# Reordering of the gated FFN-to-second-attention pipeline: weight mixing, GELU and the B+8-step loops on the scalar, vector and tensor engines

A Trainium2 kernel in raw Bass, reviewed for correctness before it was run.

## The reference

~~~python
import numpy as np
import jax
import jax.numpy as jnp
def _softmax(x, axis=-1):
    return jax.nn.softmax(x, axis=axis)
def _gelu(x):
    return jax.nn.gelu(x, approximate=True)
def _silu(x):
    return jax.nn.silu(x)
def _sigmoid(x):
    return jax.nn.sigmoid(x)
def _layernorm(x, axis=-1, eps=1e-05):
    m = jnp.mean(x, axis=axis, keepdims=True)
    v = jnp.var(x, axis=axis, keepdims=True)
    return (x - m) / jnp.sqrt(v + eps)
def _scatter_add(tgt, idx, src, axis=0):
    return tgt.at[idx].add(src)
def _segment_sum(src, seg, n):
    return jax.ops.segment_sum(src, seg, n)
kernel_name = 'mk_flamingo_gated_d2_seqx_r8_8a50b4'
def setup_inputs(seed: int=0):
    np.random.seed(seed)
    _w = jnp.asarray
    def _rec_inputs():
        import jax
        import jax.numpy as jnp
        _rk = jax.random.key(seed)
        x = 0.0002417 + 0.9998 * jax.random.normal(jax.random.fold_in(_rk, 1), (8, 128, 128), jnp.float32)
        _lenS = 128 - jax.random.randint(jax.random.fold_in(_rk, 7), (8,), 0, max(1, 128 // 4) + 1, jnp.int32)
        _lenS2 = 128 - jax.random.randint(jax.random.fold_in(_rk, 8), (8,), 0, max(1, 128 // 4) + 1, jnp.int32)
        _ctx_1024P = jax.random.normal(jax.random.fold_in(_rk, 11), (8, 16, 128), jnp.float32)
        _ctx_1024c = jax.random.dirichlet(jax.random.fold_in(_rk, 511), 0.3 * jnp.ones((16,), jnp.float32), (8, 128))
        _ctx_1024t = jnp.einsum('bsk,bkd->bsd', _ctx_1024c, _ctx_1024P)
        _ctx_1024t = _ctx_1024t * jax.lax.rsqrt(jnp.mean(jnp.square(_ctx_1024t)) + 1e-12) * 0.953939
        ctx_1024 = 7.22013e-05 + 1.00017 * (_ctx_1024t + 0.3 * jax.random.normal(jax.random.fold_in(_rk, 611), (8, 128, 128), jnp.float32))
        _validS = jnp.arange(128)[None, :] < _lenS[:, None]
        _validS2 = jnp.arange(128)[None, :] < _lenS2[:, None]
        _causal = jnp.tril(jnp.ones((128, 128), dtype=bool))
        mask_Bx1xSxS2_ik1 = jnp.where(jnp.broadcast_to(_validS2[:, None, None, :], (8, 1, 128, 128)), 1, 0).astype(jnp.int32)
        mask_BxS2_if1 = jnp.where(jnp.ones((8, 128), dtype=bool), 1, 0).astype(jnp.int32)
        _g = jax.random.normal(jax.random.fold_in(_rk, 9001), (2, 2), jnp.float32)
        _g = jnp.sign(_g) * jnp.maximum(jnp.abs(_g), 1.0) + (_g == 0) * 1.0
        g_xattn = _g[0]
        g_ffn = _g[1]
        return (x, ctx_1024, mask_Bx1xSxS2_ik1, mask_BxS2_if1, g_xattn, g_ffn)
    x, ctx_1024, mask_Bx1xSxS2_ik1, mask_BxS2_if1, g_xattn, g_ffn = _rec_inputs()
    def _L0_xattn_setup():
        import jax, jax.numpy as jnp
        import numpy as np
        HEADS = 16
        EMBED = 128
        HEAD_DIM = EMBED // HEADS
        key = jax.random.key(seed)
        ks = jax.random.split(key, 6)
        N, S, E = (4, 256, EMBED)
        return {'value': jax.random.normal(ks[0], (N, S, E), dtype=jnp.float32), 'key': jax.random.normal(ks[1], (N, S, E), dtype=jnp.float32), 'query': jax.random.normal(ks[2], (N, S, E), dtype=jnp.float32), 'mask': jax.random.randint(ks[3], (N, 1, S, S), 0, 2, dtype=jnp.int32), 'w_out': jax.random.normal(ks[4], (E, E), dtype=jnp.float32) * E ** (-0.5), 'b_out': jax.random.normal(ks[5], (E,), dtype=jnp.float32) * 0.01}
    _L0_xattn_all = _L0_xattn_setup()
    _L0_xattn_in = {k: v for k, v in _L0_xattn_all.items() if k in ('w_out', 'b_out')}
    del _L0_xattn_all
    def _L0_ffn_setup():
        import jax, jax.numpy as jnp
        import numpy as np
        B, S, H, F, E = (8, 256, 128, 512, 8)
        INIT_LAMBDA = 0.2
        key = jax.random.key(seed)
        ks = jax.random.split(key, 12)
        std = 0.02
        return {'hidden_states': jax.random.normal(ks[0], (B, S, H), jnp.float32), 'gate_w1': jax.random.normal(ks[1], (H, H), jnp.float32) * 0.01, 'gate_b1': jnp.zeros((H,), jnp.float32), 'gate_w2': jax.random.normal(ks[2], (E, H), jnp.float32) * 0.01, 'gate_b2': jnp.full((E,), INIT_LAMBDA, jnp.float32), 'W1': jax.random.normal(ks[3], (F, H), jnp.float32) * std, 'b1': jax.random.normal(ks[4], (F,), jnp.float32) * std, 'W2': jax.random.normal(ks[5], (H, F), jnp.float32) * std, 'b2': jax.random.normal(ks[6], (H,), jnp.float32) * std, 'TW1': jax.random.normal(ks[7], (E, F, H), jnp.float32) * std, 'Tb1': jax.random.normal(ks[8], (E, F), jnp.float32) * std, 'TW2': jax.random.normal(ks[9], (E, H, F), jnp.float32) * std, 'Tb2': jax.random.normal(ks[10], (E, H), jnp.float32) * std}
    _L0_ffn_all = _L0_ffn_setup()
    _L0_ffn_in = {k: v for k, v in _L0_ffn_all.items() if k in ('gate_w1', 'gate_b1', 'gate_w2', 'gate_b2', 'W1', 'b1', 'W2', 'b2', 'TW1', 'Tb1', 'TW2', 'Tb2')}
    del _L0_ffn_all
    def _L1_xattn_setup():
        import jax, jax.numpy as jnp
        import numpy as np
        M_DIM = 128
        H_DIM = 128
        NEG = -1000000000.0
        key = jax.random.key(seed)
        ks = jax.random.split(key, 9)
        B, S = (4, 256)
        q = jax.random.normal(ks[0], (B, S, M_DIM), dtype=jnp.float32)
        k = jax.random.normal(ks[1], (B, S, M_DIM), dtype=jnp.float32)
        v = jax.random.normal(ks[2], (B, S, M_DIM), dtype=jnp.float32)
        attention_mask = jnp.ones((B, S), dtype=jnp.int32)
        sc = 1.0 / np.sqrt(M_DIM)
        Wq_w = jax.random.normal(ks[3], (H_DIM, M_DIM), dtype=jnp.float32) * sc
        Wq_b = jnp.zeros((H_DIM,), dtype=jnp.float32)
        Wk_w = jax.random.normal(ks[4], (H_DIM, M_DIM), dtype=jnp.float32) * sc
        Wk_b = jnp.zeros((H_DIM,), dtype=jnp.float32)
        Wv_w = jax.random.normal(ks[5], (H_DIM, M_DIM), dtype=jnp.float32) * sc
        Wv_b = jnp.zeros((H_DIM,), dtype=jnp.float32)
        return {'q': q, 'k': k, 'v': v, 'attention_mask': attention_mask, 'Wq_w': Wq_w, 'Wq_b': Wq_b, 'Wk_w': Wk_w, 'Wk_b': Wk_b, 'Wv_w': Wv_w, 'Wv_b': Wv_b}
    _L1_xattn_all = _L1_xattn_setup()
    _L1_xattn_in = {k: v for k, v in _L1_xattn_all.items() if k in ('Wq_w', 'Wq_b', 'Wk_w', 'Wk_b', 'Wv_w', 'Wv_b')}
    del _L1_xattn_all
    def _L1_ffn_setup():
        import jax, jax.numpy as jnp
        import numpy as np
        E = 16
        H = 128
        F = 256
        TOP_K = 1
        B, S = (2, 128)
        key = jax.random.key(seed)
        ks = jax.random.split(key, 7)
        s = 0.02
        return {'hidden_states': jax.random.normal(ks[0], (B, S, H), jnp.float32), 'w_router': jax.random.normal(ks[1], (E, H), jnp.float32) * s, 'gate_up_proj': jax.random.normal(ks[2], (E, H, 2 * F), jnp.float32) * s, 'down_proj': jax.random.normal(ks[3], (E, F, H), jnp.float32) * s, 'w_gate': jax.random.normal(ks[4], (F, H), jnp.float32) * s, 'w_up': jax.random.normal(ks[5], (F, H), jnp.float32) * s, 'w_down': jax.random.normal(ks[6], (H, F), jnp.float32) * s}
    _L1_ffn_all = _L1_ffn_setup()
    _L1_ffn_in = {k: v for k, v in _L1_ffn_all.items() if k in ('w_router', 'gate_up_proj', 'down_proj', 'w_gate', 'w_up', 'w_down')}
    del _L1_ffn_all
    return {'x': x, 'ctx_1024': ctx_1024, 'mask_Bx1xSxS2_ik1': mask_Bx1xSxS2_ik1, 'mask_BxS2_if1': mask_BxS2_if1, 'g_xattn': g_xattn, 'g_ffn': g_ffn, 'L0_xattn_w_out': _L0_xattn_in['w_out'], 'L0_xattn_b_out': _L0_xattn_in['b_out'], 'L0_ffn_gate_w1': _L0_ffn_in['gate_w1'], 'L0_ffn_gate_b1': _L0_ffn_in['gate_b1'], 'L0_ffn_gate_w2': _L0_ffn_in['gate_w2'], 'L0_ffn_gate_b2': _L0_ffn_in['gate_b2'], 'L0_ffn_W1': _L0_ffn_in['W1'], 'L0_ffn_b1': _L0_ffn_in['b1'], 'L0_ffn_W2': _L0_ffn_in['W2'], 'L0_ffn_b2': _L0_ffn_in['b2'], 'L0_ffn_TW1': _L0_ffn_in['TW1'], 'L0_ffn_Tb1': _L0_ffn_in['Tb1'], 'L0_ffn_TW2': _L0_ffn_in['TW2'], 'L0_ffn_Tb2': _L0_ffn_in['Tb2'], 'L1_xattn_Wq_w': _L1_xattn_in['Wq_w'], 'L1_xattn_Wq_b': _L1_xattn_in['Wq_b'], 'L1_xattn_Wk_w': _L1_xattn_in['Wk_w'], 'L1_xattn_Wk_b': _L1_xattn_in['Wk_b'], 'L1_xattn_Wv_w': _L1_xattn_in['Wv_w'], 'L1_xattn_Wv_b': _L1_xattn_in['Wv_b'], 'L1_ffn_w_router': _L1_ffn_in['w_router'], 'L1_ffn_gate_up_proj': _L1_ffn_in['gate_up_proj'], 'L1_ffn_down_proj': _L1_ffn_in['down_proj'], 'L1_ffn_w_gate': _L1_ffn_in['w_gate'], 'L1_ffn_w_up': _L1_ffn_in['w_up'], 'L1_ffn_w_down': _L1_ffn_in['w_down']}
def reference(x, ctx_1024, mask_Bx1xSxS2_ik1, mask_BxS2_if1, g_xattn, g_ffn, L0_xattn_w_out, L0_xattn_b_out, L0_ffn_gate_w1, L0_ffn_gate_b1, L0_ffn_gate_w2, L0_ffn_gate_b2, L0_ffn_W1, L0_ffn_b1, L0_ffn_W2, L0_ffn_b2, L0_ffn_TW1, L0_ffn_Tb1, L0_ffn_TW2, L0_ffn_Tb2, L1_xattn_Wq_w, L1_xattn_Wq_b, L1_xattn_Wk_w, L1_xattn_Wk_b, L1_xattn_Wv_w, L1_xattn_Wv_b, L1_ffn_w_router, L1_ffn_gate_up_proj, L1_ffn_down_proj, L1_ffn_w_gate, L1_ffn_w_up, L1_ffn_w_down):
    import jax
    import jax.numpy as jnp
    def _L0_xattn_ref(value, key, query, mask, w_out, b_out):
        import jax, jax.numpy as jnp
        import numpy as np
        HEADS = 16
        EMBED = 128
        HEAD_DIM = EMBED // HEADS
        N, Q, E = query.shape
        K = key.shape[1]
        H, D = (HEADS, HEAD_DIM)
        q = query.reshape(N, Q, H, D)
        k = key.reshape(N, K, H, D)
        v = value.reshape(N, K, H, D)
        energy = jnp.einsum('nqhd,nkhd->nhqk', q, k)
        energy = jnp.where(mask == 0, jnp.float32(-1e+22), energy)
        attn = jax.nn.softmax(energy / jnp.sqrt(jnp.float32(E)), axis=-1)
        out = jnp.einsum('nhqk,nkhd->nqhd', attn, v).reshape(N, Q, H * D)
        return out @ w_out.T + b_out
    def _L0_ffn_ref(hidden_states, gate_w1, gate_b1, gate_w2, gate_b2, W1, b1, W2, b2, TW1, Tb1, TW2, Tb2):
        import jax, jax.numpy as jnp
        import numpy as np
        B, S, H, F, E = (8, 256, 128, 512, 8)
        INIT_LAMBDA = 0.2
        x = hidden_states
        h = jax.nn.relu(jnp.einsum('bsh,oh->bso', x, gate_w1) + gate_b1)
        g = jnp.einsum('bso,eo->bse', h, gate_w2) + gate_b2
        g = g.mean(axis=1)
        mW1 = W1 + jnp.einsum('be,efh->bfh', g, TW1)
        mb1 = b1 + g @ Tb1
        mW2 = W2 + jnp.einsum('be,ehf->bhf', g, TW2)
        mb2 = b2 + g @ Tb2
        u = jax.nn.gelu(jnp.einsum('bsh,bfh->bsf', x, mW1) + mb1[:, None, :])
        out = jnp.einsum('bsf,bhf->bsh', u, mW2) + mb2[:, None, :]
        return out
    def _L1_xattn_ref(q, k, v, attention_mask, Wq_w, Wq_b, Wk_w, Wk_b, Wv_w, Wv_b):
        import jax, jax.numpy as jnp
        import numpy as np
        M_DIM = 128
        H_DIM = 128
        NEG = -1000000000.0
        qh = jnp.einsum('bsm,hm->bsh', q, Wq_w) + Wq_b
        kh = jnp.einsum('bsm,hm->bsh', k, Wk_w) + Wk_b
        vh = jnp.einsum('bsm,hm->bsh', v, Wv_w) + Wv_b
        scores = jnp.einsum('bqh,bkh->bqk', qh, kh) / jnp.sqrt(jnp.float32(H_DIM))
        pad = attention_mask.astype(bool)[:, None, :]
        scores = jnp.where(pad, scores, NEG)
        Sq, Sk = (scores.shape[1], scores.shape[2])
        causal = jnp.tril(jnp.ones((Sq, Sk), dtype=bool))
        scores = jnp.where(causal[None, :, :], scores, NEG)
        attn = jax.nn.softmax(scores, axis=-1)
        out = jnp.einsum('bqk,bkh->bqh', attn, vh)
        return out
    def _L1_ffn_ref(hidden_states, w_router, gate_up_proj, down_proj, w_gate, w_up, w_down):
        import jax, jax.numpy as jnp
        import numpy as np
        E = 16
        H = 128
        F = 256
        TOP_K = 1
        B, S = (2, 128)
        b, s, h = hidden_states.shape
        x = hidden_states.reshape(-1, h)
        logits = x @ w_router.T
        _, top_idx = jax.lax.top_k(logits, TOP_K)
        mask = jax.nn.one_hot(top_idx, E, dtype=logits.dtype).sum(axis=1)
        scores = jax.nn.sigmoid(logits) * mask
        masked_inputs = scores.T[:, :, None] * x[None, :, :]
        gate_up = jnp.einsum('eth,ehf->etf', masked_inputs, gate_up_proj)
        gate, up = jnp.split(gate_up, 2, axis=-1)
        expert_out = jnp.einsum('etf,efh->eth', up * jax.nn.silu(gate), down_proj)
        shared = jax.nn.silu(x @ w_gate.T) * (x @ w_up.T) @ w_down.T
        out = shared + expert_out.sum(axis=0)
        return out.reshape(b, s, h)
    x = x + jnp.tanh(g_xattn[0]) * _L0_xattn_ref(ctx_1024, ctx_1024, _layernorm(x, axis=-1), mask_Bx1xSxS2_ik1, L0_xattn_w_out, L0_xattn_b_out)
    x = x + jnp.tanh(g_ffn[0]) * _L0_ffn_ref(_layernorm(x, axis=-1), L0_ffn_gate_w1, L0_ffn_gate_b1, L0_ffn_gate_w2, L0_ffn_gate_b2, L0_ffn_W1, L0_ffn_b1, L0_ffn_W2, L0_ffn_b2, L0_ffn_TW1, L0_ffn_Tb1, L0_ffn_TW2, L0_ffn_Tb2)
    x = x + jnp.tanh(g_xattn[1]) * _L1_xattn_ref(_layernorm(x, axis=-1), ctx_1024, ctx_1024, mask_BxS2_if1, L1_xattn_Wq_w, L1_xattn_Wq_b, L1_xattn_Wk_w, L1_xattn_Wk_b, L1_xattn_Wv_w, L1_xattn_Wv_b)
    x = x + jnp.tanh(g_ffn[1]) * _L1_ffn_ref(_layernorm(x, axis=-1), L1_ffn_w_router, L1_ffn_gate_up_proj, L1_ffn_down_proj, L1_ffn_w_gate, L1_ffn_w_up, L1_ffn_w_down)
    return x
_drawn_inputs = setup_inputs
def setup_inputs(seed=0):
    import zlib
    import numpy as np
    out = dict(_drawn_inputs(seed))
    spreads = {'g_ffn': (-1.0, 0.6),
     'L0_ffn_gate_b1': (0.0, 0.8),
     'L0_ffn_gate_b2': (0.20000000298023224, 0.6),
     'L1_xattn_Wq_b': (0.0, 0.336),
     'L1_xattn_Wk_b': (0.0, 0.8),
     'L1_xattn_Wv_b': (0.0, 0.1)}
    factors = {'L0_xattn_b_out': 7.454,
     'L0_ffn_gate_w1': 8.0,
     'L0_ffn_gate_w2': 8.0,
     'L0_ffn_b1': 8.0,
     'L0_ffn_b2': 4.071,
     'L0_ffn_Tb1': 8.0,
     'L0_ffn_Tb2': 8.0,
     'L1_ffn_w_router': 8.0,
     'L1_ffn_gate_up_proj': 8.0,
     'L1_ffn_down_proj': 8.0,
     'L1_ffn_w_gate': 8.0,
     'L1_ffn_w_up': 8.0,
     'L1_ffn_w_down': 8.0}
    for name, (base, spread) in spreads.items():
        noise = np.random.default_rng([zlib.crc32(name.encode()), seed]).standard_normal(out[name].shape)
        drawn = base * np.exp(spread * noise) if base else spread * noise
        out[name] = jnp.asarray(drawn.astype(out[name].dtype))
    for name, factor in factors.items():
        out[name] = (out[name] * factor).astype(out[name].dtype)
    return out
~~~

## The kernel before

This version passed the check below.

Parts that the change does not touch are left out, as marked.

~~~python
from contextlib import ExitStack
import concourse.bass as bass
from concourse import mybir
ALU = mybir.AluOpType
ACT = mybir.ActivationFunctionType
F32 = mybir.dt.float32
BF16 = mybir.dt.bfloat16
I32 = mybir.dt.int32
U32 = mybir.dt.uint32
X = mybir.AxisListType.X
P = 128
MASKED_L0 = -1.0e22
MASKED_L1 = -1.0e30
EPS = 1e-5
LN_EXP_SET = "natural_log_exp_and_others"
NO_TOKEN = 1 << 20
def flamingo_gated_blocks(nc, a, out):
    B, S, D = a["x"].shape
    HEADS = 16
    HD = D // HEADS
    E0, F0, _ = a["L0_ffn_TW1"].shape
    FC = F0 // P
    RO = P // E0
# ... lines 24 to 27 left out
    SCALE = float(D) ** -0.5
    HG = 4
    UB = HEADS // HG
    UNITS = UB * B
    TILES = B * S // P + E1 - 1
    MIN_PAIRS = B * S // P // 2
    LOADED = TILES + 1
    ROW = D + 1
    ctx = ExitStack()
    with ctx:
        def sb(name, shape, dt=F32):
            return ctx.enter_context(nc.sbuf_tensor(name, shape, dt))
        bank = [ctx.enter_context(nc.psum_tensor(f"bank{i}", [P, 512], F32)) for i in range(8)]
        token_rows = nc.dram_tensor("token_rows", (B, S, D), F32, kind="Internal").ap()
        sorted_rows = nc.dram_tensor("sorted_rows", (LOADED * P, ROW), F32, kind="Internal").ap()
# ... lines 43 to 117 left out
        den1 = sb("den1", [P, B])
        rden1 = sb("rden1", [P, B])
        logit_max = sb("logit_max", [P, B])
        score = sb("score", [P, B])
# ... lines 122 to 145 left out
        LOADS = [(0, 2), (2, 5), (5, LOADED)]
# ... lines 147 to 149 left out
        names = """gates_loaded x_loaded0 x_loaded1 c_loaded0 c_loaded1 mask_loaded0 mask_loaded1 w_loaded small_loaded tw1_loaded tw2_loaded experts_loaded
# ... lines 151 to 156 left out
            projected x1_made xn2_made xn2_T xn2_T_out gate_hidden gate_summed
            gate_out g_made g_spread g_mixed mb1_made g_rows_made mixed mixed_out hidden gelu_made ffn_out x2_made
            var3_ready rstd3_ready xn3_made xn3_T xn3_T_out q_ready q_out scores1 max1_made probs1 probs1_T probs1_T_out
            attn1 x3_made var4_ready rstd4_ready xn4_made xn4_T xn4_T_out
            logits logit_max_made exp_made one_hot_made ranks slots_made tiles_made rows_scaled rows_filled rows_sorted
            shared_hidden shared_silu shared_act shared_out acc_made
            tiles_loaded0 tiles_loaded1 tiles_loaded2 tile_copied tile_T tile_T_out tile_hidden tile_silu tile_act act_T_ready act_T_out
            tile_y y_ready last_scattered scatter_begun routed_loaded0 routed_loaded1 out_made out_stored y_scattered0 y_scattered1""".split()
        sem = {n: ctx.enter_context(nc.semaphore(n)) for n in names}
# ... lines 166 to 173 left out
        END = UNITS + 9
        GROUPS = [(-1, "cT", 0, 0, "s"), (-1, "cT", 1, 2, "s"), (-1, "xn", 0, 1, "v"),
# ... lines 176 to 179 left out
        W_GROUPS = [(0, 2), (2, 4), (4, 8), (8, 12), (12, 16), (16, 19)]
# ... lines 181 to 188 left out
        def chain_row(step, offset):
            b, r = divmod(step - offset, UB)
            return b if r == 0 and 0 <= b < B else None
        STEPS = END
        @block.sync
        def _(sp):
            def load(dst, src, s, **kw):
                sp.dma_start(dst, src, **kw).then_inc(sem[s], 16)
            for h in range(2):
                rows = slice(4 * h, 4 * h + 4)
                load(x[:, rows, :], a["x"][rows].rearrange("b s d -> s b d"), f"x_loaded{h}")
                if h == 0:
# ... lines 201 to 250 left out
        def _(pool):
# ... lines 252 to 273 left out
            def make_keys(b):
                pool.wait_ge(*pre_emptied("cT", b // 4))
                if b >= 2:
                    pool.wait_ge(sem["scores"], UB * (b - 1))
                n = HG if b == 0 else HEADS
                for h in range(0, HEADS, n):
                    pool.tensor_tensor(keys[b % 2][:, h:h + n, :], cT[:, b:b + 1, :].to_broadcast([P, n, P]),
                                       head_of[:, h:h + n].unsqueeze(2).to_broadcast([P, n, P]), ALU.mult
                                       ).then_inc(sem["keys_made"], 1)
            pool.wait_ge(sem["heads_made"], 1)
# ... lines 284 to 290 left out
            pool.wait_ge(*pre_emptied("w", 0))
            pool.tensor_scalar(w_t[:, WO, :], w_t[:, WO, :], tgate[:, 0:1], None, ALU.mult).then_inc(sem["wout_scaled"], 1)
            pool.wait_ge(sem["small_loaded"], 11 * 16)
            step(pool.tensor_scalar(b_out[:], b_out[:], tgate[:, 0:1], None, ALU.mult))
            pool.tensor_scalar(b_q[:], b_q[:], SCALE, None, ALU.mult).then_inc(sem["bq_scaled"], 1)
            pool.wait_ge(sem["xn_written"], B)
            pool.tensor_tensor(x[:], x[:], b_out[:, :].unsqueeze(1).to_broadcast([P, B, D]), ALU.add
                               ).then_inc(sem["x_plus_bout"], 1)
            make_vals(2)
# ... lines 300 to 327 left out
            pool.wait_ge(*pre_emptied("v", 1))
            pool.tensor_scalar(vh[:], vh[:], tgate[:, 1:2], None, ALU.mult).then_inc(sem["vh_scaled"], 1)
            pool.wait_ge(sem["g_made"], 1)
            pool.wait_ge(sem["consts_made"], 3)
# ... lines 332 to 358 left out
        def _(act):
            A = nc.scalar.activation
            steps = [0]
            def step(i):
                steps[0] += 1
                i.then_inc(sem["scalar_step"], 1)
                act.wait_ge(sem["scalar_step"], steps[0])
            def inv_std(n, rows, done):
                step(A(var_ln[:, rows], mv[:, n, rows, 1], ACT.Ln, bias=eps[:, 0:1]))
                A(rstd[:, n, rows], var_ln[:, rows], ACT.Exp, scale=-0.5).then_inc(sem[done], 1)
            act.dma_start(gates[:, 0:2], as_row(a["g_xattn"]).partition_broadcast(P)).then_inc(sem["gates_loaded"], 16)
            act.dma_start(gates[:, 2:4], as_row(a["g_ffn"]).partition_broadcast(P)).then_inc(sem["gates_loaded"], 16)
            act.dma_start(c[:, 0:4, :], a["ctx_1024"][0:4].rearrange("b s d -> s b d")).then_inc(sem["c_loaded0"], 16)
            act.wait_ge(sem["gates_loaded"], 32)
            A(tgate[:], gates[:], ACT.Tanh).then_inc(sem["tanh_made"], 1)
            nc.scalar.preload_act_table_set(LN_EXP_SET)
            def empty_groups(s):
                for n, what, j, at, e in groups_at(s, "s"):
                    act.wait_ge(sem["pre_ready"], n + 1)
                    if what == "k":
                        act.wait_ge(sem["small_loaded"], 11 * 16)
                        i = A(kT[:, 4 * j:4 * j + 4, :], in_bank(at), ACT.Identity, bias=b_k[:, 0:1])
                    elif what == "cT":
                        i = A(cT[:, 4 * j:4 * j + 4, :], in_bank(at), ACT.Copy)
                    else:
                        lo, hi = W_GROUPS[j]
                        i = A(w_t[:, lo:hi, :], in_bank(at, hi - lo), ACT.Copy)
                    i.then_inc(sem["pre_out_s"], 1)
            def first_inv_std(h):
                act.wait_ge(sem["var_ready"], h + 1)
                inv_std(0, slice(4 * h, 4 * h + 4), "rstd_ready")
            act.wait_ge(sem["eps_made"], 1)
            first_inv_std(0)
            empty_groups(-1)
            for s in range(STEPS):
# ... lines 394 to 401 left out
                if s < UNITS:
# ... lines 403 to 405 left out
                    for h in range(HG):
                        i = A(probs[s % 3][:, h, :], bank[s % 3][:, h * P:(h + 1) * P], ACT.Exp,
                              bias=neg_max[:, s, h:h + 1])
                    i.then_inc(sem["probs_made"], 1)
                b = chain_row(s, 2 * UB - 2)
                if b is not None:
                    act.wait_ge(sem["heads_out"], UB * (b + 1))
                    if b >= 1:
                        act.wait_ge(sem["heads_back"], b)
                    A(o_headsT[:], in_bank(5 + b % 2), ACT.Copy).then_inc(sem["heads_T_out"], 1)
                b = chain_row(s, 2 * UB)
                if b is not None:
                    act.wait_ge(sem["var_ready"], b + 3)
                    inv_std(1, slice(b, b + 1), "rstd_ready")
                b = chain_row(s, 2 * UB + 2)
                if b is not None:
                    act.wait_ge(sem["gate_hidden"], b + 1)
                    A(relu_out[:], bank[7][:, P:2 * P], ACT.Relu, bias=b_g1[:, 0:1], accum_out=h_sum[:, b:b + 1]
                      ).then_inc(sem["gate_summed"], 1)
                    act.wait_ge(sem["gate_summed"], b + 1)
                if s == 0:
                    first_inv_std(1)
                empty_groups(s)
            act.wait_ge(sem["gate_out"], 1)
            A(gT[:], bank[2][0:E0, 0:B], ACT.Identity, scale=1.0 / S, bias=b_g2[:, 0:1]).then_inc(sem["g_made"], 1)
            empty_groups(END)
            empty_groups(END + 1)
            act.wait_ge(sem["mb1_made"], 1)
            for b in range(B):
                act.wait_ge(sem["hidden"], b + 1)
                for f in range(FC):
                    i = A(uT[:, b, f, :], bank[b % 2][:, f * P:(f + 1) * P], ACT.Gelu_apprx_tanh, bias=mb1[:, f, b:b + 1])
                i.then_inc(sem["gelu_made"], 1)
            nc.scalar.preload_act_table_set(LN_EXP_SET)
            act.wait_ge(sem["bq_scaled"], 1)
            for s in range(B + 8):
                if 2 <= s < B + 2:
                    b = s - 2
                    act.wait_ge(sem["xn3_T"], b + 1)
                    A(xnT[:, b, :], bank[2 + b % 2][:, 0:P], ACT.Copy).then_inc(sem["xn3_T_out"], 1)
                if 7 <= s < B + 7:
                    b = s - 7
                    act.wait_ge(sem["xn4_T"], b + 1)
                    A(xnT[:, b, :], bank[7][:, 0:P], ACT.Copy).then_inc(sem["xn4_T_out"], 1)
                if 5 <= s < B + 5:
                    b = s - 5
                    act.wait_ge(sem["var4_ready"], b + 1)
                    inv_std(3, slice(b, b + 1), "rstd4_ready")
                if s < B:
                    act.wait_ge(sem["var3_ready"], s + 1)
                    inv_std(2, slice(s, s + 1), "rstd3_ready")
                if 3 <= s < B + 3:
                    b = s - 3
                    act.wait_ge(sem["max1_made"], b + 1)
                    A(p1[:, b, :], bank[4 + b % 2][:, 0:P], ACT.Exp, bias=neg_max1[:, b:b + 1],
                      accum_out=den1[:, b:b + 1]).then_inc(sem["probs1"], 1)
                if 4 <= s < B + 4:
                    b = s - 4
                    act.wait_ge(sem["probs1_T"], b + 1)
                    if b >= 2:
                        act.wait_ge(sem["attn1"], b - 1)
                    A(p1T[b % 2][:], bank[6][:, 0:P], ACT.Copy).then_inc(sem["probs1_T_out"], 1)
                if 2 <= s < B + 2:
                    b = s - 2
                    act.wait_ge(sem["q_ready"], b + 1)
                    if b >= 2:
                        act.wait_ge(sem["scores1"], b - 1)
                    A(q1T[b % 2][:], bank[2 + b % 2][:, P:2 * P], ACT.Identity, scale=SCALE, bias=b_q[:, 0:1]
                      ).then_inc(sem["q_out"], 1)
            act.wait_ge(sem["logit_max_made"], 1)
            A(score[:], logit_max[:], ACT.Exp, scale=-1.0).then_inc(sem["exp_made"], 1)
            for i in range(4):
                act.wait_ge(sem["shared_hidden"], 2 * i + 1)
                if i >= 2:
                    act.wait_ge(sem["shared_act"], i - 1)
                A(silu_sh[i % 2], bank[3 + 2 * (i % 2)][:], ACT.Silu).then_inc(sem["shared_silu"], 1)
            act.wait_ge(sem["tiles_made"], 1)
            inner = act.value_load(inner_i[0:1, 0:1], min_val=MIN_PAIRS - 1, max_val=TILES // 2 - 1)
            def tile_T_out(k, t):
                act.wait_ge(sem["tile_T"], t + 1)
                A(xs_T[k % 2], bank[k % 2][:, 0:P], ACT.Copy).then_inc(sem["tile_T_out"], 1)
            def tile_copy(k, t):
                A(xs_in[k % 2][:], sorted_in[:, bass.ds(t, 1), 0:D].rearrange("p a d -> p (a d)"), ACT.Copy
                  ).then_inc(sem["tile_copied"], 1)
            def tile_silu(k, t):
                act.wait_ge(sem["tile_hidden"], t + 1)
                A(silu_g[k % 2], bank[2 + k % 2][:, 0:F1], ACT.Silu).then_inc(sem["tile_silu"], 1)
            def pair(i):
                for k in (0, 1):
                    t = 2 * i + k
                    tile_T_out(k + 3, t + 3)
                    tile_copy(k + 4, t + 4)
                    tile_silu(k + 2, t + 2)
            act.wait_ge(sem["tiles_loaded0"], 16)
# ... lines 500 to 515 left out
        def _(v):
            steps = [0]
            def step(i):
                steps[0] += 1
                i.then_inc(sem["vector_step"], 1)
                v.wait_ge(sem["vector_step"], steps[0])
            def row_stats(n, b):
                step(v.bn_stats(stats[:, b, :], x[:, b, :]))
                return v.bn_aggr(mv[:, n, b, :], stats[:, b, :])
            def normed(n, b, done):
                v.tensor_scalar(xn[:, b, :], x[:, b, :], mv[:, n, b, 0:1], rstd[:, n, b:b + 1],
                                ALU.subtract, ALU.mult).then_inc(sem[done], 1)
            v.wait_ge(sem["ident_made"], 1)
            v.tensor_reduce(head_of[:], ident[:, :].rearrange("p (h d) -> p h d", d=HD), X, ALU.add
                            ).then_inc(sem["heads_made"], 1)
            v.tensor_reduce(same_row[:], ident[:, :].rearrange("p (e r) -> p r e", r=RO), X, ALU.add
                            ).then_inc(sem["vector_step"], 1)
            step(v.tensor_copy(spread[:, :].rearrange("p (e r) -> p e r", r=RO),
# ... lines 534 to 544 left out
            def make_mask(h):
                rows = slice(4 * h, 4 * h + 4)
                v.wait_ge(sem[f"mask_loaded{h}"], 16)
                v.tensor_scalar(mask_b[:, rows, :], mask_i[:, rows, :], 0.0, MASKED_L0, ALU.is_equal, ALU.mult
                                ).then_inc(sem["mask_made"], 1)
            def first_normed(h):
# ... lines 551 to 553 left out
            def empty_groups(s):
                for n, what, j, at, e in groups_at(s, "v"):
                    v.wait_ge(sem["pre_ready"], n + 1)
                    rows = slice(4 * j, 4 * j + 4)
                    if what == "xn":
                        i = v.tensor_scalar(xnT[:, rows, :], in_bank(at), SCALE, None, ALU.mult)
                    elif what == "k":
                        v.wait_ge(sem["small_loaded"], 11 * 16)
                        i = v.tensor_scalar(kT[:, rows, :], in_bank(at), b_k[:, 0:1], None, ALU.add)
                    elif what == "v":
                        v.wait_ge(sem["small_loaded"], 11 * 16)
                        i = v.tensor_tensor(vh[:, rows, :], in_bank(at), b_v[:, :].unsqueeze(1).to_broadcast([P, 4, D]),
                                            ALU.add)
                    elif what == "small":
                        step(v.tensor_copy(gate2T[:], bank[at][:, 0:E0]))
                        i = v.tensor_copy(routerT[:], bank[at][:, E0:E0 + E1])
                    else:
                        lo, hi = W_GROUPS[j]
                        i = v.tensor_copy(w_t[:, lo:hi, :], in_bank(at, hi - lo))
# ... lines 573 to 577 left out
            for s in range(STEPS):
# ... lines 579 to 588 left out
                if b is not None:
                    heads = bank[5 + b % 2][:, :].rearrange("p (h d) -> p h d", d=32)
                    v.wait_ge(sem["heads_back"], b + 1)
                    step(v.reciprocal(rden[:, b, :], heads[:, :, HD]))
                    if b >= 2:
                        v.wait_ge(sem["o_T"], b - 1)
                    v.tensor_tensor(o_rows[b % 2][:], heads[:, :, 0:HD],
                                    rden[:, b, :].unsqueeze(2).to_broadcast([P, HEADS, HD]), ALU.mult
                                    ).then_inc(sem["o_normed"], 1)
                b = chain_row(s, 2 * UB)
                if b is not None:
                    v.wait_ge(sem["projected"], b + 1)
                    v.wait_ge(sem["x_plus_bout"], 1)
                    v.tensor_tensor(x[:, b, :], bank[7][:, P:2 * P], x[:, b, :], ALU.add).then_inc(sem["x1_made"], 1)
                    v.wait_ge(sem["x1_made"], b + 1)
                    row_stats(1, b).then_inc(sem["var_ready"], 1)
                b = chain_row(s, 2 * UB + 1)
                if b is not None:
# ... lines 607 to 613 left out
                if s == 6:
                    v.wait_ge(sem["small_loaded"], 11 * 16)
                    v.tensor_scalar(pad_f[:], pad_i, 0.0, MASKED_L1, ALU.is_equal, ALU.mult
                                    ).then_inc(sem["pad_copied"], 1)
                empty_groups(s)
            v.wait_ge(sem["g_spread"], 1)
            step(v.tensor_copy(g_col[:], bank[2][:, 16:16 + B]))
            v.tensor_tensor(g_mix[:], g_col[:, :].unsqueeze(2).to_broadcast([P, B, RO]),
                            same_row[:, :].unsqueeze(1).to_broadcast([P, B, RO]), ALU.mult).then_inc(sem["g_mixed"], 1)
            empty_groups(END)
            v.wait_ge(sem["g_spread"], 2)
            v.tensor_tensor(mb1[:], bank[7][:, 0:FC * B].rearrange("p (c b) -> p c b", b=B),
                            b_1[:, :].unsqueeze(2).to_broadcast([P, FC, B]), ALU.add).then_inc(sem["mb1_made"], 1)
            w1_rows = w_t[:, W1:W1 + FC, :].rearrange("p c (q r) -> p (c q) r", r=RO)
            for m in range(16):
                v.wait_ge(sem["mixed"], m + 1)
                src = bank[3 + m % 4][:, :].rearrange("p (j b r) -> p j b r", b=B, r=RO)
                if m < 8:
                    to = mW1T[:, :, 4 * m:4 * m + 4, :]
                    base = w1_rows[:, 4 * m:4 * m + 4, :]
                else:
                    f, h = divmod(m - 8, 2)
                    to = mW2T[:, :, f, 4 * h:4 * h + 4, :]
                    base = w_t[:, W2 + f, :].rearrange("p (q r) -> p q r", r=RO)[:, 4 * h:4 * h + 4, :]
                v.tensor_tensor(to.rearrange("p b j r -> p j b r"), src, base.unsqueeze(2).to_broadcast([P, 4, B, RO]),
                                ALU.add).then_inc(sem["mixed_out"], 1)
            for s in range(B + 8):
                if 1 <= s < B + 1:
                    b = s - 1
                    v.wait_ge(sem["rstd3_ready"], b + 1)
                    normed(2, b, "xn3_made")
                if 5 <= s < B + 5:
                    b = s - 5
                    step(v.reciprocal(rden1[:, b:b + 1], den1[:, b:b + 1]))
                    v.wait_ge(sem["attn1"], b + 1)
                    v.scalar_tensor_tensor(out=x[:, b, :], in0=bank[6][:, P:2 * P], scalar=rden1[:, b:b + 1],
                                           in1=x[:, b, :], op0=ALU.mult, op1=ALU.add).then_inc(sem["x3_made"], 1)
                    v.wait_ge(sem["x3_made"], b + 1)
                    row_stats(3, b).then_inc(sem["var4_ready"], 1)
                if 6 <= s < B + 6:
                    b = s - 6
                    v.wait_ge(sem["rstd4_ready"], b + 1)
                    normed(3, b, "xn4_made")
                if s < B:
                    v.wait_ge(sem["ffn_out"], s + 1)
                    v.scalar_tensor_tensor(out=x[:, s, :], in0=bank[s % 2][:, 0:P], scalar=tgate[:, 2:3],
                                           in1=x[:, s, :], op0=ALU.mult, op1=ALU.add).then_inc(sem["x2_made"], 1)
                    v.wait_ge(sem["x2_made"], s + 1)
                    row_stats(2, s).then_inc(sem["var3_ready"], 1)
                if 3 <= s < B + 3:
                    b = s - 3
                    v.wait_ge(sem["scores1"], b + 1)
                    v.tensor_reduce(neg_max1[:, b:b + 1], bank[4 + b % 2][:, 0:P], X, ALU.max, negate=True
                                    ).then_inc(sem["max1_made"], 1)
            v.wait_ge(sem["logits"], 1)
            v.wait_ge(sem["consts_made"], 7)
            logits = bank[7][:, P:P + B * E1].rearrange("p (b e) -> p b e", e=E1)
            experts = expert_no[:, :].unsqueeze(1).to_broadcast([P, B, E1])
            v.tensor_reduce(logit_max[:], logits, X, ALU.max).then_inc(sem["logit_max_made"], 1)
            v.wait_ge(sem["logit_max_made"], 1)
            step(v.tensor_tensor(tmp_be[:], logits, logit_max[:, :].unsqueeze(2).to_broadcast([P, B, E1]), ALU.is_equal))
            step(v.scalar_tensor_tensor(out=tmp_be[:], in0=tmp_be[:], scalar=-float(E1), in1=experts, op0=ALU.mult, op1=ALU.add))
            step(v.tensor_reduce(choice[:], tmp_be[:], X, ALU.min))
            step(v.tensor_scalar(choice[:], choice[:], float(E1), None, ALU.add))
            choices = choice[:, :].unsqueeze(2).to_broadcast([P, B, E1])
            v.tensor_tensor(one_hot_b[:], experts, choices, ALU.is_equal).then_inc(sem["one_hot_made"], 1)
            v.tensor_tensor(one_hot[:], experts, choices, ALU.is_equal).then_inc(sem["vector_step"], 1)
            steps[0] += 1
            v.wait_ge(sem["exp_made"], 1)
            step(v.tensor_scalar(score[:], score[:], 1.0, None, ALU.add))
            step(v.reciprocal(score[:], score[:]))
            for b in range(B // 2):
                v.tensor_scalar(x_rows[:, b, 0:D], xn[:, b, :], score[:, b:b + 1], None, ALU.mult
                                ).then_inc(sem["rows_scaled"], 1)
            v.wait_ge(sem["ranks"], 1)
            step(v.tensor_scalar(tiles_i[:], bank[2][:, 256:256 + E1], float(P - 1), None, ALU.add))
            step(v.tensor_scalar(tiles_i[:], tiles_i[:], 7, None, ALU.logical_shift_right))
            step(v.tensor_copy(tiles_f[:], tiles_i[:]))
            step(v.tensor_tensor(tmp_ee[:], lower[:], tiles_f[:, :].unsqueeze(1).to_broadcast([P, E1, E1]), ALU.mult))
            step(v.tensor_reduce(first[:], tmp_ee[:], X, ALU.add))
            ranks = bank[2][:, 128:128 + B * E1].rearrange("p (b e) -> p b e", e=E1)
            step(v.scalar_tensor_tensor(out=tmp_be[:], in0=first[:, :].unsqueeze(1).to_broadcast([P, B, E1]),
                                        scalar=float(P), in1=ranks, op0=ALU.mult, op1=ALU.add))
            step(v.tensor_tensor(tmp_be[:], tmp_be[:], one_hot[:], ALU.mult))
            step(v.tensor_reduce(slot_f[:], tmp_be[:], X, ALU.add))
            v.tensor_copy(slot_i[:], slot_f[:]).then_inc(sem["slots_made"], 1)
            for b in range(B // 2, B):
                v.tensor_scalar(x_rows[:, b, 0:D], xn[:, b, :], score[:, b:b + 1], None, ALU.mult
                                ).then_inc(sem["rows_scaled"], 1)
            step(v.tensor_tensor(end_tile[:], first[:], tiles_f[:], ALU.add))
            step(v.tensor_tensor(tmp_te[:], tile_no[:, :].unsqueeze(2).to_broadcast([P, LOADED, E1]),
                                 end_tile[:, :].unsqueeze(1).to_broadcast([P, LOADED, E1]), ALU.is_ge))
            step(v.tensor_reduce(tile_expert_f[:], tmp_te[:], X, ALU.add))
            step(v.tensor_scalar(tile_expert[:], tile_expert_f[:], float(E1 - 1), None, ALU.min))
            step(v.tensor_scalar(inner_i[:], end_tile[:, E1 - 1:E1], -2.0, None, ALU.add))
            v.tensor_scalar(inner_i[:], inner_i[:], 1, None, ALU.logical_shift_right).then_inc(sem["tiles_made"], 1)
            for i in range(4):
# ... lines 711 to 713 left out
                v.tensor_tensor(sharedT[:, f, 4 * h:4 * h + 4, :].rearrange("p b t -> p (b t)"),
                                bank[4 + 2 * (i % 2)][:], silu_sh[i % 2], ALU.mult).then_inc(sem["shared_act"], 1)
            for h in range(2):
                v.wait_ge(sem["shared_out"], h + 1)
                xh = x[:, 4 * h:4 * h + 4, :].rearrange("p b t -> p (b t)")
                v.scalar_tensor_tensor(out=xh, in0=bank[7 * (1 - h)][:], scalar=tgate[:, 3:4], in1=xh,
                                       op0=ALU.mult, op1=ALU.add).then_inc(sem["acc_made"], 1)
            v.wait_ge(sem["tiles_made"], 1)
            inner = v.value_load(inner_i[0:1, 0:1], min_val=MIN_PAIRS - 1, max_val=TILES // 2 - 1)
            def tile_act(k, t):
                v.wait_ge(sem["tile_silu"], t + 1)
                v.tensor_tensor(act_r[k % 2], bank[2 + k % 2][:, F1:2 * F1], silu_g[k % 2], ALU.mult
                                ).then_inc(sem["tile_act"], 1)
            def act_T_out(k, t):
                v.wait_ge(sem["act_T_ready"], t + 1)
                v.tensor_copy(act_T[k % 2], in_bank(4 + k % 2, C1)).then_inc(sem["act_T_out"], 1)
            def y_scaled(k, t, scattered):
# ... lines 731 to 733 left out
                v.wait_ge(sem["tile_y"], t + 1)
                v.tensor_scalar(y_out[k % 2], bank[6 + k % 2][:, 0:P], tgate[:, 3:4], None, ALU.mult
                                ).then_inc(sem["y_ready"], 1)
            tile_act(0, 0)
            def pair(i, first=False):
                for k in (0, 1):
                    t = 2 * i + k
                    act_T_out(k, t)
                    tile_act(k + 1, t + 1)
                    y_scaled(k, t, None if first else 16 * i)
            pair(0, first=True)
            with v.Fori(1, inner + 1) as i:
# ... lines 746 to 748 left out
            for h in range(2):
                v.wait_ge(sem[f"routed_loaded{h}"], 16)
                half = routed_in[:, 4 * h:4 * h + 4, :]
                v.tensor_tensor(half, half, x[:, 4 * h:4 * h + 4, :], ALU.add).then_inc(sem["out_made"], 1)
        @block.tensor
        def _(pe):
# ... lines 755 to 758 left out
            def col(i, n=1):
                return slice(i * P, (i + n) * P)
            def run_groups(s):
                for n, what, j, at, e in groups_at(s):
# ... lines 763 to 765 left out
                    if at < 7 and s > 0:
                        if before_it[-1][0] > 0:
                            pe.wait_ge(*pre_emptied(*before_it[-1][1:3]))
                        else:
                            pe.wait_ge(sem["probs_made"], UNITS)
                    to = bank[at]
# ... lines 772 to 787 left out
                    elif what == "k":
                        pe.wait_ge(*pre_emptied("w", 1))
                        i = mm(to[:], w_t[:, WK, :], cT[:, 4 * j:4 * j + 4, :], start=True, stop=True)
                    else:
                        for m in range(4):
                            i = mm(to[:, col(m)], cT[:, 4 * j + m, :], w_t[:, WV, :], start=True, stop=True)
# ... lines 794 to 800 left out
            for s in range(STEPS):
                if s < UNITS:
                    b, g = divmod(s, UB)
                    pe.wait_ge(sem["keys_made"], g + 1 if b == 0 else UB + b)
                    if s == UNITS // 2:
                        pe.wait_ge(*pre_emptied("xn", 1))
# ... lines 807 to 813 left out
                if b is not None:
                    pe.wait_ge(sem["o_normed"], b + 1)
                    if b == 0:
                        pe.wait_ge(*pre_emptied("xn", 1))
                    else:
                        pe.wait_ge(sem["gate_summed"], b)
                    transpose(bank[7][:, 0:P], o_rows[b % 2][:, :, :].rearrange("p h d -> p (h d)")
# ... lines 821 to 856 left out
                if b is not None:
                    pe.wait_ge(sem["xn2_T_out"], b + 1)
                    mm(bank[7][:, col(1)], w_t[:, GW1, :], xnT[:, b, :], start=True, stop=True).then_inc(sem["gate_hidden"], 1)
                run_groups(s)
            pe.wait_ge(sem["gate_summed"], B)
            mm(bank[2][0:E0, 0:B], gate2T[:], h_sum[:], start=True, stop=True).then_inc(sem["gate_out"], 1)
            run_groups(END)
            pe.wait_ge(sem["g_made"], 1)
            mm(bank[2][:, 16:16 + B], spread[:], gT[:], start=True, stop=True).then_inc(sem["g_spread"], 1)
            for f in range(FC):
                n = mm(bank[7][:, f * B:(f + 1) * B], tb1[:, col(f)], gT[:], start=True, stop=True)
            n.then_inc(sem["g_spread"], 1)
            run_groups(END + 1)
            pe.wait_ge(sem["g_mixed"], 1)
            pe.wait_ge(sem["tw1_loaded"], 16 * E0)
            pe.wait_ge(sem["tw2_loaded"], 16 * E0)
            def mix(m):
                if m >= 4:
                    pe.wait_ge(sem["mixed_out"], m - 3)
                for j in range(4):
                    f, h = divmod(m - 8, 2)
                    w = tw1[:, 4 * m + j, :] if m < 8 else tw2[:, 4 * h + j, col(f)]
                    n = mm(bank[3 + m % 4][:, col(j)], w, g_mix[:], start=True, stop=True)
                n.then_inc(sem["mixed"], 1)
            for m in range(8):
                mix(m)
            pe.wait_ge(*pre_emptied("w", 5))
            for b in range(B):
                if b < 2:
                    pe.wait_ge(sem["mixed_out"], 8)
                else:
                    pe.wait_ge(sem["gelu_made"], b - 1)
                for f in range(FC):
                    n = mm(bank[b % 2][:, col(f)], mW1T[:, b, :, :].rearrange("p q r -> p (q r)")[:, col(f)],
                           xnT[:, b, :], start=True, stop=True)
                n.then_inc(sem["hidden"], 1)
                mix(8 + b)
            pe.wait_ge(sem["mixed_out"], 16)
            pe.wait_ge(sem["gelu_made"], B)
            pe.wait_ge(sem["pad_made"], 1)
            pe.wait_ge(sem["vh_scaled"], 1)
            pe.wait_ge(sem["g_rows_made"], 1)
            for s in range(B + 8):
                if 5 <= s < B + 5:
                    b = s - 5
                    pe.wait_ge(sem["probs1_T_out"], b + 1)
                    mm(bank[6][:, col(1)], p1T[b % 2][:], vh[:, b, :], start=True, stop=True).then_inc(sem["attn1"], 1)
                if 2 <= s < B + 2:
                    b = s - 2
                    pe.wait_ge(sem["xn3_made"], b + 1)
                    if b >= 2:
                        pe.wait_ge(sem["q_out"], b - 1)
                    transpose(bank[2 + b % 2][:, 0:P], xn[:, b, :]).then_inc(sem["xn3_T"], 1)
                if 8 <= s:
                    b = s - 8
                    pe.wait_ge(sem["xn4_T_out"], b + 1)
                    n = mm(bank[7][:, P + b * E1:P + (b + 1) * E1], xnT[:, b, :], routerT[:], start=True, stop=True)
                    if b == B - 1:
                        n.then_inc(sem["logits"], 1)
                if 7 <= s < B + 7:
                    b = s - 7
                    pe.wait_ge(sem["xn4_made"], b + 1)
                    transpose(bank[7][:, 0:P], xn[:, b, :]).then_inc(sem["xn4_T"], 1)
                if s < B:
                    if s >= 2:
                        pe.wait_ge(sem["x2_made"], s - 1)
                    o = bank[s % 2][:, 0:P]
                    for f in range(FC):
                        mm(o, uT[:, s, f, :], mW2T[:, s, f, :, :].rearrange("p q r -> p (q r)"), start=(f == 0), stop=False)
                    mm(o, g_rows[:, s, :], tb2[:], start=False, stop=True).then_inc(sem["ffn_out"], 1)
                if 3 <= s < B + 3:
                    b = s - 3
                    pe.wait_ge(sem["q_out"], b + 1)
                    if b >= 2:
                        pe.wait_ge(sem["probs1"], b - 1)
                    o = bank[4 + b % 2][:, 0:P]
                    mm(o, q1T[b % 2][:], kT[:, b, :], start=True, stop=False)
                    mm(o, ident_b[:], pad_b[:, b, :], start=False, stop=True).then_inc(sem["scores1"], 1)
                if 4 <= s < B + 4:
                    b = s - 4
                    pe.wait_ge(sem["probs1"], b + 1)
                    if b >= 1:
                        pe.wait_ge(sem["x3_made"], b)
                    transpose(bank[6][:, 0:P], p1[:, b, :]).then_inc(sem["probs1_T"], 1)
                if 2 <= s < B + 2:
                    b = s - 2
                    pe.wait_ge(sem["xn3_T_out"], b + 1)
                    mm(bank[2 + b % 2][:, col(1)], w_t[:, WQ, :], xnT[:, b, :], start=True, stop=True
                       ).then_inc(sem["q_ready"], 1)
# ... lines 946 to 1012 left out
            def pair(i, first=False, last=False):
                e = experts_of(2 * i, 3 if last else 5)
                for k in (0, 1):
                    t = 2 * i + k
# ... lines 1017 to 1028 left out
_INS = ['x', 'ctx_1024', 'mask_Bx1xSxS2_ik1', 'mask_BxS2_if1', 'g_xattn', 'g_ffn', 'L0_xattn_w_out', 'L0_xattn_b_out',
# ... lines 1030 to 1033 left out
def kernel(**inputs):
# ... lines 1035 to 1040 left out
    for name in _INS:
        arr = _np.ascontiguousarray(inputs[name])
        arrays[f"in_{name}"] = arr
        args[name] = nc.dram_tensor(f"in_{name}", arr.shape, _mybir.dt.from_np(arr.dtype), kind="ExternalInput").ap()
    out = nc.dram_tensor("out_x", inputs["x"].shape, _mybir.dt.float32, kind="ExternalOutput").ap()
# ... lines 1046 to 1049 left out
~~~

## The change

The change shortens the pipeline from the adapted FFN into the second attention block. It preloads the tanh-GELU table set before its first use and runs the weight mixing two groups further ahead of the hidden matmuls. It lets the first FFN output matmul start once its own bank is free, instead of waiting for every GELU. In the B+8-step loops the scalar and vector work is reordered so that results another engine is waiting for are produced earlier in each step.

~~~diff
--- before.py
+++ after.py
@@ -429,8 +429,9 @@
             act.wait_ge(sem["gate_out"], 1)
             A(gT[:], bank[2][0:E0, 0:B], ACT.Identity, scale=1.0 / S, bias=b_g2[:, 0:1]).then_inc(sem["g_made"], 1)
             empty_groups(END)
             empty_groups(END + 1)
+            nc.scalar.preload_act_table_set("gelu_apprx_tanh_and_others")
             act.wait_ge(sem["mb1_made"], 1)
             for b in range(B):
                 act.wait_ge(sem["hidden"], b + 1)
                 for f in range(FC):
@@ -442,24 +443,16 @@
                 if 2 <= s < B + 2:
                     b = s - 2
                     act.wait_ge(sem["xn3_T"], b + 1)
                     A(xnT[:, b, :], bank[2 + b % 2][:, 0:P], ACT.Copy).then_inc(sem["xn3_T_out"], 1)
+                if 5 <= s < B + 5:
+                    b = s - 5
+                    act.wait_ge(sem["var4_ready"], b + 1)
+                    inv_std(3, slice(b, b + 1), "rstd4_ready")
                 if 7 <= s < B + 7:
                     b = s - 7
                     act.wait_ge(sem["xn4_T"], b + 1)
                     A(xnT[:, b, :], bank[7][:, 0:P], ACT.Copy).then_inc(sem["xn4_T_out"], 1)
-                if 5 <= s < B + 5:
-                    b = s - 5
-                    act.wait_ge(sem["var4_ready"], b + 1)
-                    inv_std(3, slice(b, b + 1), "rstd4_ready")
-                if s < B:
-                    act.wait_ge(sem["var3_ready"], s + 1)
-                    inv_std(2, slice(s, s + 1), "rstd3_ready")
-                if 3 <= s < B + 3:
-                    b = s - 3
-                    act.wait_ge(sem["max1_made"], b + 1)
-                    A(p1[:, b, :], bank[4 + b % 2][:, 0:P], ACT.Exp, bias=neg_max1[:, b:b + 1],
-                      accum_out=den1[:, b:b + 1]).then_inc(sem["probs1"], 1)
                 if 4 <= s < B + 4:
                     b = s - 4
                     act.wait_ge(sem["probs1_T"], b + 1)
                     if b >= 2:
@@ -471,8 +464,16 @@
                     if b >= 2:
                         act.wait_ge(sem["scores1"], b - 1)
                     A(q1T[b % 2][:], bank[2 + b % 2][:, P:2 * P], ACT.Identity, scale=SCALE, bias=b_q[:, 0:1]
                       ).then_inc(sem["q_out"], 1)
+                if s < B:
+                    act.wait_ge(sem["var3_ready"], s + 1)
+                    inv_std(2, slice(s, s + 1), "rstd3_ready")
+                if 3 <= s < B + 3:
+                    b = s - 3
+                    act.wait_ge(sem["max1_made"], b + 1)
+                    A(p1[:, b, :], bank[4 + b % 2][:, 0:P], ACT.Exp, bias=neg_max1[:, b:b + 1],
+                      accum_out=den1[:, b:b + 1]).then_inc(sem["probs1"], 1)
             act.wait_ge(sem["logit_max_made"], 1)
             A(score[:], logit_max[:], ACT.Exp, scale=-1.0).then_inc(sem["exp_made"], 1)
             for i in range(4):
                 act.wait_ge(sem["shared_hidden"], 2 * i + 1)
@@ -637,18 +638,20 @@
                     base = w_t[:, W2 + f, :].rearrange("p (q r) -> p q r", r=RO)[:, 4 * h:4 * h + 4, :]
                 v.tensor_tensor(to.rearrange("p b j r -> p j b r"), src, base.unsqueeze(2).to_broadcast([P, 4, B, RO]),
                                 ALU.add).then_inc(sem["mixed_out"], 1)
             for s in range(B + 8):
+                if 5 <= s < B + 5:
+                    b = s - 5
+                    step(v.reciprocal(rden1[:, b:b + 1], den1[:, b:b + 1]))
+                    v.wait_ge(sem["attn1"], b + 1)
+                    v.scalar_tensor_tensor(out=x[:, b, :], in0=bank[6][:, P:2 * P], scalar=rden1[:, b:b + 1],
+                                           in1=x[:, b, :], op0=ALU.mult, op1=ALU.add).then_inc(sem["x3_made"], 1)
                 if 1 <= s < B + 1:
                     b = s - 1
                     v.wait_ge(sem["rstd3_ready"], b + 1)
                     normed(2, b, "xn3_made")
                 if 5 <= s < B + 5:
                     b = s - 5
-                    step(v.reciprocal(rden1[:, b:b + 1], den1[:, b:b + 1]))
-                    v.wait_ge(sem["attn1"], b + 1)
-                    v.scalar_tensor_tensor(out=x[:, b, :], in0=bank[6][:, P:2 * P], scalar=rden1[:, b:b + 1],
-                                           in1=x[:, b, :], op0=ALU.mult, op1=ALU.add).then_inc(sem["x3_made"], 1)
                     v.wait_ge(sem["x3_made"], b + 1)
                     row_stats(3, b).then_inc(sem["var4_ready"], 1)
                 if 6 <= s < B + 6:
                     b = s - 6
@@ -657,15 +660,16 @@
                 if s < B:
                     v.wait_ge(sem["ffn_out"], s + 1)
                     v.scalar_tensor_tensor(out=x[:, s, :], in0=bank[s % 2][:, 0:P], scalar=tgate[:, 2:3],
                                            in1=x[:, s, :], op0=ALU.mult, op1=ALU.add).then_inc(sem["x2_made"], 1)
-                    v.wait_ge(sem["x2_made"], s + 1)
-                    row_stats(2, s).then_inc(sem["var3_ready"], 1)
                 if 3 <= s < B + 3:
                     b = s - 3
                     v.wait_ge(sem["scores1"], b + 1)
                     v.tensor_reduce(neg_max1[:, b:b + 1], bank[4 + b % 2][:, 0:P], X, ALU.max, negate=True
                                     ).then_inc(sem["max1_made"], 1)
+                if s < B:
+                    v.wait_ge(sem["x2_made"], s + 1)
+                    row_stats(2, s).then_inc(sem["var3_ready"], 1)
             v.wait_ge(sem["logits"], 1)
             v.wait_ge(sem["consts_made"], 7)
             logits = bank[7][:, P:P + B * E1].rearrange("p (b e) -> p b e", e=E1)
             experts = expert_no[:, :].unsqueeze(1).to_broadcast([P, B, E1])
@@ -877,23 +881,22 @@
                     f, h = divmod(m - 8, 2)
                     w = tw1[:, 4 * m + j, :] if m < 8 else tw2[:, 4 * h + j, col(f)]
                     n = mm(bank[3 + m % 4][:, col(j)], w, g_mix[:], start=True, stop=True)
                 n.then_inc(sem["mixed"], 1)
-            for m in range(8):
+            for m in range(10):
                 mix(m)
             pe.wait_ge(*pre_emptied("w", 5))
+            pe.wait_ge(sem["mixed_out"], 8)
             for b in range(B):
-                if b < 2:
-                    pe.wait_ge(sem["mixed_out"], 8)
-                else:
+                if b >= 2:
                     pe.wait_ge(sem["gelu_made"], b - 1)
                 for f in range(FC):
                     n = mm(bank[b % 2][:, col(f)], mW1T[:, b, :, :].rearrange("p q r -> p (q r)")[:, col(f)],
                            xnT[:, b, :], start=True, stop=True)
                 n.then_inc(sem["hidden"], 1)
-                mix(8 + b)
+                if b < B - 2:
+                    mix(10 + b)
             pe.wait_ge(sem["mixed_out"], 16)
-            pe.wait_ge(sem["gelu_made"], B)
             pe.wait_ge(sem["pad_made"], 1)
             pe.wait_ge(sem["vh_scaled"], 1)
             pe.wait_ge(sem["g_rows_made"], 1)
             for s in range(B + 8):
@@ -917,8 +920,9 @@
                     b = s - 7
                     pe.wait_ge(sem["xn4_made"], b + 1)
                     transpose(bank[7][:, 0:P], xn[:, b, :]).then_inc(sem["xn4_T"], 1)
                 if s < B:
+                    pe.wait_ge(sem["gelu_made"], B - 1 + s if s < 2 else s + 1)
                     if s >= 2:
                         pe.wait_ge(sem["x2_made"], s - 1)
                     o = bank[s % 2][:, 0:P]
                     for f in range(FC):
~~~

## The check

The check is the build for the chip, then a run in the instruction-level simulator with its race detector on. The run must end, and the outputs must be finite and agree with the reference within bounds. The ways it can end:

A. it passes
B. a data race: two accesses to the same memory (SBUF, PSUM or DRAM) that nothing orders, a PSUM bank conflict among them
C. a semaphore race: a wait that different increments can meet, or an increment or clear that is not ordered with a wait and can change what the wait sees
D. deadlock or hang: instructions wait on each other for ever, whether the build finds the cycle, the simulator stops, or the run times out
E. NaN or inf turns up in an output or on the way
F. wrong values: finite, but they differ from the reference by more than the check allows
G. a read of memory that was never written or still holds another tile's data, or an access out of bounds
H. the build refuses the kernel: no space, an operand or instruction that the hardware rules do not allow, or a check of the builder such as low-precision accumulation
I. the chip stops the program with an error

## The review, before the run

**Notation.** B = 8, and s is the trip of the `range(B + 8)` loops. In trip s, ACT makes Exp for b = s-3, and V normalises attention for b = s-5.

**`den1` (least trusted).** ACT writes it in `A(p1[:, b, :], ..., accum_out=den1[:, b:b + 1])`, which increments `probs1`. V reads it in `step(v.reciprocal(rden1[:, b:b + 1], den1[:, b:b + 1]))`. V never waits on `probs1`, and the `attn1` wait comes after the reciprocal. Order must therefore be transitive: V in trip s reads `den1[s-5]`, written by ACT at trip s-2.

Before the change, two things gave that order:
- `v.wait_ge(sem["rstd3_ready"], b + 1)` stood ahead of the reciprocal. It reached ACT trip s-1, past that Exp, for s up to 8.
- ACT made `probs1_T_out` and `q_out` after Exp within a trip. V's `attn1` and `scores1` waits of trip s-1 therefore covered ACT's Exp of trip s-2, which serves the later trips.

After the change the reciprocal opens the V trip, and Exp closes the ACT trip. Everything V knows when trip s begins comes from its trip s-1:
- `attn1` for b = s-6 follows `probs1_T_out` from ACT trip s-2, now before Exp.
- `rstd3_ready` for b = s-2 comes from ACT trip s-2, before Exp.
- `scores1` for b = s-4 needs `q_out` from ACT trip s-2, now before Exp. Its `probs1` wait reaches only b = s-6.
- `rstd4_ready` and `ffn_out` reach no further.

The first case is s = 5, b = 0. V trip 4 has `rstd3_ready` >= 4 and `scores1` >= 2, which reach ACT trip 3 up to `rstd3`. `den1[0]` is written by the last instruction of that trip. PE does wait for `probs1` >= 1 before transposing `p1`, but after issuing `scores1` for b = 1. V hears of that only through `attn1`, one line too late. In simulated time the Exp probably finishes first, so the values may be right, but nothing orders the read and the write.

**Mix groups 8 and 9.** They now precede `pe.wait_ge(*pre_emptied("w", 5))`. V reads `w_t[:, W2 + f, :]` for them after waiting only on `mixed`. If ACT empties the W2 group late, that old wait may have been the ordering. The group table is not shown, so this stays a second suspicion of the same kind.

**Mix counts.** `range(10)` plus `mix(10 + b)` for b < 6 gives 16 groups. From m = 4 on, each waits `mixed_out` >= m-3 on its bank, and `mixed_out` >= 8 precedes the first read of `mW1T`. Safe.

**GELU against FFN banks.** Bank 0 last held hidden b = 6, so `gelu_made` >= 7 at s = 0 suffices. Bank 1 held b = 7, and s = 1 waits for 8. `uT[:, s]` is covered, and later trips wait on `x2_made`. Safe.

**Other PSUM reuse.** Banks 2 and 3 are held by `q_out` and `xn3_T_out`. Banks 4 and 5 are held by `probs1` >= b-1, and V's maximum precedes Exp. Bank 6 is held by `x3_made` and `probs1_T_out`. Bank 7 is held by `xn4_T_out`. Safe.

**SBUF reuse.** `p1T` waits `attn1`, `q1T` waits `scores1`, and `row_stats` still waits `x2_made` or `x3_made`. `xnT` is rewritten only after PE's earlier read. Safe.

**Deadlock.** In trip s, ACT's `var4` needs `attn1` from `probs1_T_out` of trip s-1. Its `probs1_T` needs Exp of trip s-1, and `var3` needs `scores1` from `q_out` of trip s-1. V's `rstd3` and `rstd4` waits need ACT trip s-1. There is no cycle.

**Semaphores.** Each touched semaphore has one producer and only rises.

**Build and numerics.** The new set name must exist. The Trainium skill's ScalarE page treats the tanh-GELU set as separate from `gelu_and_others`, so it is plausible. The Ln/Exp set is reloaded before the loop. Arithmetic, shapes and dtypes are unchanged.

Chances: A 4%, B 87%, C 1%, D 2%, E 1%, F 1%, G 1%, H 3%, I 0%.

Forecast: B

## The result

The version failed with a data race.

~~~text
RaceCondition: Single-core race (core 0)
READ(den1) without proper synchronization with prior op WRITE(den1) which is Activation instruction #238, but this READ is only synchronized with Activation instructions through #237.
Prior Instruction I-720 : ACT Activation wait:S[max1_made]>=1 out=[dt.float32@c_set:[[1024, 128], [1, 128]], dt.float32@den1_set:[[8, 128], [1, 1]]] in=[dt.float32@bank4_set:[[512, 128], [1, 128]], dt.float32@neg_max1_set:[[8, 128], [1, 1]], 1, 0] func=ActivationFunctionType.Exp  update:S[probs1]++1
Current Instruction I-1354 : DVE Reciprocal out=[dt.float32@rden1_set:[[8, 128], [1, 1]]] in=[dt.float32@den1_set:[[8, 128], [1, 1]]]  update:S[vector_step]++1
~~~

## The repair

A later version passed the same check. Against the failing version:

~~~diff
--- before.py
+++ after.py
@@ -635,18 +635,19 @@
                 else:
                     f, h = divmod(m - 8, 2)
                     to = mW2T[:, :, f, 4 * h:4 * h + 4, :]
                     base = w_t[:, W2 + f, :].rearrange("p (q r) -> p q r", r=RO)[:, 4 * h:4 * h + 4, :]
                 v.tensor_tensor(to.rearrange("p b j r -> p j b r"), src, base.unsqueeze(2).to_broadcast([P, 4, B, RO]),
                                 ALU.add).then_inc(sem["mixed_out"], 1)
             for s in range(B + 8):
                 if 5 <= s < B + 5:
                     b = s - 5
+                    v.wait_ge(sem["probs1"], b + 1)
                     step(v.reciprocal(rden1[:, b:b + 1], den1[:, b:b + 1]))
                     v.wait_ge(sem["attn1"], b + 1)
                     v.scalar_tensor_tensor(out=x[:, b, :], in0=bank[6][:, P:2 * P], scalar=rden1[:, b:b + 1],
                                            in1=x[:, b, :], op0=ALU.mult, op1=ALU.add).then_inc(sem["x3_made"], 1)
                 if 1 <= s < B + 1:
                     b = s - 1
                     v.wait_ge(sem["rstd3_ready"], b + 1)
                     normed(2, b, "xn3_made")
                 if 5 <= s < B + 5:
~~~

## Why

**The fault.** ACT writes `den1` in `A(p1[:, b, :], ..., accum_out=den1[:, b:b + 1]).then_inc(sem["probs1"], 1)`. V reads it in `step(v.reciprocal(rden1[:, b:b + 1], den1[:, b:b + 1]))` without ever waiting on `probs1`. The next line's `attn1` wait would cover the write, but it stands after the read. In both versions the order could come only through waits on other semaphores, and the change removed it.

**Before the change.** For b = 0 the reciprocal is in V trip 5.
- `v.wait_ge(sem["rstd3_ready"], b + 1)` stood ahead of it with value 5. That count comes from ACT trip 4, after the Exp of ACT trip 3.
- V's `scores1` >= 2 wait in trip 4 also covered it. PE makes that score after `q_out` >= 2, from ACT trip 3, where `q_out` then stood after the Exp.

**After the change.** The reciprocal opens V's trip, and the Exp closes ACT's trip. The last waits V passed, in trip 4, reach this far:
- `rstd3_ready` >= 4 comes from ACT trip 3, from the instruction just before the Exp.
- `scores1` >= 2 rests on `q_out` >= 2, now also before the Exp. For b = 1, PE has no `probs1` wait ahead of its scores, because that wait is under `if b >= 2`.
- `ffn_out` >= 5 is raised by PE before its first `probs1` wait, which precedes the transpose of `p1`.

So V is ordered with ACT up to, but not including, the Exp of trip 3.

**The message.** The prior write carries `wait:S[max1_made]>=1`, so it is the Exp for b = 0. It is Activation instruction #238, and the read is synchronised "only ... through #237". One short agrees with the count: #237 should be the second instruction of `inv_std(2, ...)` in ACT trip 3, the one that raises `rstd3_ready` to 4.

**Which move did it.** By the same tracing (not run), the race at b = 0 needs both moves.
- With V's move and the old ACT order, `scores1` through `q_out`, and at b = 7 `attn1` through `probs1_T_out`, still cover the write.
- With ACT's new order and the old V order, `rstd3_ready` covers b = 0 to 3. From b = 4 (s = 9) that wait is over and nothing is left, so a race would appear there.

**The repair.** It is one line: `v.wait_ge(sem["probs1"], b + 1)` before the reciprocal. The Exp that writes column b also raises `probs1` to b + 1, as the message's `update:S[probs1]++1` shows, and it is the only increment of `probs1` in the printed code. The order is therefore direct for every b and no longer depends on instruction order elsewhere. That is a cure, not a silencing.

It adds no cycle. V trip s waits for the Exp of ACT trip s-2, which needs `max1_made` from V trip s-2. Nor does it wait for anything new, since the following `attn1` wait already depends on the same Exp through PE.

**What else is cleared.** The repair leaves everything else alone: the mix groups moved ahead of `pre_emptied("w", 5)`, the per-trip `gelu_made` waits, the table preload and the new ACT order. That version passed, so none of these fails the check.

**Not settled.** The run stopped at the race. Whether the failing version would have given right values in simulated time is not shown.

## On a chip

The order is missing on a chip too: the Trainium skill's "Trainium Architecture — The Big Picture" says the engines run in parallel and synchronise only through semaphores, so the reciprocal could take an old `den1` and `x` would be scaled wrongly with no error. By the code, V has several instructions and waits to pass between `rstd3_ready` >= 4 and the reciprocal while ACT has only the Exp to run, so stale data looks unlikely in practice. Nothing shown measures it.

## The review in hindsight

The review forecast B and named the same buffer, writer, reader and first case: `den1`, "s = 5, b = 0".

The deciding step was to list every semaphore wait V had passed before the moved reciprocal and trace each one to a position inside ACT's trip. It found that V's knowledge "reach[es] ACT trip 3 up to `rstd3`" and that "`den1[0]` is written by the last instruction of that trip". The tool's #237 against #238 is that same gap of one instruction. It also saw that PE's `probs1` wait comes after its score matmul.

One consequence it did not draw: it says the old cover through `attn1` and `scores1` "serves the later trips". Through `q_out` and `scores1` it already covered b = 0, so moving V's reciprocal alone would have stayed ordered (not run). That means the new ACT order was as necessary to this failure as the move in V.

The second suspicion, mix groups 8 and 9 ahead of the `pre_emptied("w", 5)` wait, was rightly left below the first. The repaired version keeps that order and passes.

## What to carry to other kernels

When instructions are reordered within one engine's loop, list the buffers whose reader never waits on the writer's own semaphore: their order is borrowed from some other wait or an explicit drain. A semaphore increment cannot cover what its engine issues after the instruction that carries it, so moving a write below the increment, or a read above the wait, can each remove that borrowed cover. Check the first and last trips apart, since the waits that lend cover start and stop at different trips. Where the writing instruction itself raises a semaphore on completion, check whether the reader waits on it, for that write's own count, before the read; such an order is not borrowed from where other instructions stand.
